# Order of VectorE's steps within a chunk, in the edge loop of both message-passing layers

A Trainium2 kernel in raw Bass, reviewed for correctness before it was run.

## The reference

~~~python
import numpy as np
import jax
import jax.numpy as jnp
def _softmax(x, axis=-1):
    return jax.nn.softmax(x, axis=axis)
def _gelu(x):
    return jax.nn.gelu(x, approximate=True)
def _silu(x):
    return jax.nn.silu(x)
def _sigmoid(x):
    return jax.nn.sigmoid(x)
def _layernorm(x, axis=-1, eps=1e-05):
    m = jnp.mean(x, axis=axis, keepdims=True)
    v = jnp.var(x, axis=axis, keepdims=True)
    return (x - m) / jnp.sqrt(v + eps)
def _scatter_add(tgt, idx, src, axis=0):
    return tgt.at[idx].add(src)
def _segment_sum(src, seg, n):
    return jax.ops.segment_sum(src, seg, n)
kernel_name = 'mk_gnn_preln_d2_gnn_r8_92948c'
def setup_inputs(seed: int=0):
    np.random.seed(seed)
    _w = jnp.asarray
    def _rec_inputs():
        import jax
        import jax.numpy as jnp
        _gk = jax.random.key(seed)
        x = -0.0009044 + 1 * jax.random.normal(jax.random.fold_in(_gk, 1), (12500, 32), jnp.float32)
        src = jax.random.randint(jax.random.fold_in(_gk, 2), (400000,), 0, 12500, jnp.int32)
        dst = jnp.minimum((12500 * jax.random.uniform(jax.random.fold_in(_gk, 3), (400000,)) ** 2.0).astype(jnp.int32), 99999)
        _o = jnp.argsort(dst, stable=True)
        src = src[_o]
        dst = dst[_o]
        edge_attr_16 = 0.000196303 + 1.00016 * jax.random.normal(jax.random.fold_in(_gk, 12), (400000, 16), jnp.float32)
        edge_attr_32 = -9.77346e-05 + 0.999888 * jax.random.normal(jax.random.fold_in(_gk, 13), (400000, 32), jnp.float32)
        return (x, src, dst, edge_attr_16, edge_attr_32)
    x, src, dst, edge_attr_16, edge_attr_32 = _rec_inputs()
    def _L0_gnn_setup():
        import jax, jax.numpy as jnp
        import numpy as np
        N = 6250
        E = 200000
        DN = 32
        DE = 16
        DI = DN + DE
        DH = 2 * DI
        def _linear_params(key, fan_in, fan_out, dtype=jnp.float32):
            k1, k2 = jax.random.split(key)
            bound = 1.0 / np.sqrt(fan_in)
            w = jax.random.uniform(k1, (fan_in, fan_out), dtype, -bound, bound)
            b = jax.random.uniform(k2, (fan_out,), dtype, -bound, bound)
            return (w, b)
        key = jax.random.key(seed)
        ks = jax.random.split(key, 7)
        x = jax.random.normal(ks[0], (N, DN), dtype=jnp.float32)
        edge_index = jax.random.randint(ks[1], (2, E), 0, N, dtype=jnp.int64)
        edge_attr = jax.random.normal(ks[2], (E, DE), dtype=jnp.float32)
        w1a, b1a = _linear_params(ks[3], DI, DH)
        w1b, b1b = _linear_params(ks[4], DH, DH)
        w2a, b2a = _linear_params(ks[5], DN + DH, DI)
        w2b, b2b = _linear_params(ks[6], DI, DN)
        return {'x': x, 'edge_index': edge_index, 'edge_attr': edge_attr, 'w1a': w1a, 'b1a': b1a, 'w1b': w1b, 'b1b': b1b, 'w2a': w2a, 'b2a': b2a, 'w2b': w2b, 'b2b': b2b}
    _L0_gnn_all = _L0_gnn_setup()
    _L0_gnn_in = {k: v for k, v in _L0_gnn_all.items() if k in ('w1a', 'b1a', 'w1b', 'b1b', 'w2a', 'b2a', 'w2b', 'b2b')}
    del _L0_gnn_all
    def _L1_gnn_setup():
        import jax, jax.numpy as jnp
        import numpy as np
        N_NODES = 6250
        N_EDGES = 200000
        D_FEAT = 32
        key = jax.random.key(seed)
        k1, k2, k3, k4 = jax.random.split(key, 4)
        node_feat = jax.random.normal(k1, (N_NODES, D_FEAT), dtype=jnp.float32)
        edge_feat = jax.random.normal(k2, (N_EDGES, D_FEAT), dtype=jnp.float32)
        eps = jnp.zeros((1,), dtype=jnp.float32)
        src = jax.random.randint(k3, (N_EDGES,), 0, N_NODES, dtype=jnp.int64)
        dst = jax.random.randint(k4, (N_EDGES,), 0, N_NODES, dtype=jnp.int64)
        return {'node_feat': node_feat, 'edge_feat': edge_feat, 'eps': eps, 'src': src, 'dst': dst}
    _L1_gnn_all = _L1_gnn_setup()
    _L1_gnn_in = {k: v for k, v in _L1_gnn_all.items() if k in ('eps',)}
    del _L1_gnn_all
    return {'x': x, 'src': src, 'dst': dst, 'edge_attr_16': edge_attr_16, 'edge_attr_32': edge_attr_32, 'L0_gnn_w1a': _L0_gnn_in['w1a'], 'L0_gnn_b1a': _L0_gnn_in['b1a'], 'L0_gnn_w1b': _L0_gnn_in['w1b'], 'L0_gnn_b1b': _L0_gnn_in['b1b'], 'L0_gnn_w2a': _L0_gnn_in['w2a'], 'L0_gnn_b2a': _L0_gnn_in['b2a'], 'L0_gnn_w2b': _L0_gnn_in['w2b'], 'L0_gnn_b2b': _L0_gnn_in['b2b'], 'L1_gnn_eps': _L1_gnn_in['eps']}
def reference(x, src, dst, edge_attr_16, edge_attr_32, L0_gnn_w1a, L0_gnn_b1a, L0_gnn_w1b, L0_gnn_b1b, L0_gnn_w2a, L0_gnn_b2a, L0_gnn_w2b, L0_gnn_b2b, L1_gnn_eps):
    import jax
    import jax.numpy as jnp
    def _L0_gnn_ref(x, edge_index, edge_attr, w1a, b1a, w1b, b1b, w2a, b2a, w2b, b2b):
        import jax, jax.numpy as jnp
        import numpy as np
        N = 6250
        E = 200000
        DN = 32
        DE = 16
        DI = DN + DE
        DH = 2 * DI
        def _linear_params(key, fan_in, fan_out, dtype=jnp.float32):
            k1, k2 = jax.random.split(key)
            bound = 1.0 / np.sqrt(fan_in)
            w = jax.random.uniform(k1, (fan_in, fan_out), dtype, -bound, bound)
            b = jax.random.uniform(k2, (fan_out,), dtype, -bound, bound)
            return (w, b)
        row = edge_index[0]
        col = edge_index[1]
        h = jnp.concatenate([x[row], edge_attr], axis=1)
        h = jnp.maximum(h @ w1a + b1a, 0.0)
        h = h @ w1b + b1b
        s = jax.ops.segment_sum(h, col, num_segments=x.shape[0])
        cnt = jax.ops.segment_sum(jnp.ones((col.shape[0],), x.dtype), col, num_segments=x.shape[0])
        agg = s / jnp.maximum(cnt, 1.0)[:, None]
        h2 = jnp.concatenate([x, agg], axis=1)
        h2 = jnp.maximum(h2 @ w2a + b2a, 0.0)
        return h2 @ w2b + b2b
    def _L1_gnn_ref(node_feat, edge_feat, eps, src, dst):
        import jax, jax.numpy as jnp
        import numpy as np
        N_NODES = 6250
        N_EDGES = 200000
        D_FEAT = 32
        m = jax.nn.relu(node_feat[src] + edge_feat)
        neigh = jax.ops.segment_sum(m, dst, num_segments=node_feat.shape[0])
        return (1.0 + eps[0]) * node_feat + neigh
    edge_index = jnp.stack([src, dst])
    h = jnp.maximum(_layernorm(x, axis=-1), 0.0)
    x = x + _L0_gnn_ref(h, edge_index, edge_attr_16, L0_gnn_w1a, L0_gnn_b1a, L0_gnn_w1b, L0_gnn_b1b, L0_gnn_w2a, L0_gnn_b2a, L0_gnn_w2b, L0_gnn_b2b)
    h = jnp.maximum(_layernorm(x, axis=-1), 0.0)
    x = x + _L1_gnn_ref(h, edge_attr_32, L1_gnn_eps, src, dst)
    return x
_drawn_inputs = setup_inputs
def setup_inputs(seed=0):
    import zlib
    import numpy as np
    out = dict(_drawn_inputs(seed))
    spreads = {}
    factors = {'edge_attr_16': 8.0,
     'L0_gnn_w1a': 8.0,
     'L0_gnn_b1a': 33.149,
     'L0_gnn_w1b': 6.31,
     'L0_gnn_b1b': 51.679,
     'L0_gnn_b2a': 30.821,
     'L0_gnn_b2b': 7.765}
    for name, (base, spread) in spreads.items():
        noise = np.random.default_rng([zlib.crc32(name.encode()), seed]).standard_normal(out[name].shape)
        drawn = base * np.exp(spread * noise) if base else spread * noise
        out[name] = jnp.asarray(drawn.astype(out[name].dtype))
    for name, factor in factors.items():
        out[name] = (out[name] * factor).astype(out[name].dtype)
    return out
~~~

## The kernel before

This version passed the check below.

Parts that the change does not touch are left out, as marked.

~~~python
from collections import namedtuple
from contextlib import ExitStack
import concourse.bass as bass
from concourse import mybir
P = 128
WINDOW = 64
WINDOW_BITS = 6
TILES = 5
CHUNK = TILES * P
SLOTS = 5
ROW_PAD = SLOTS
PIECE_BITS = 4
PICK_SLOTS = (0, 1, 2, 3, 4)
LN_EPS = 1e-5
F32 = mybir.dt.float32
F32R = mybir.dt.float32r
I32 = mybir.dt.int32
ALU = mybir.AluOpType
ACT = mybir.ActivationFunctionType
AX = mybir.AxisListType
Pick = namedtuple("Pick", "slot tile row place")
PICK_TABLE = (Pick(0, 4, 0, 0), Pick(1, 4, 1, 1), Pick(2, 4, 2, 2), Pick(3, 4, 3, 3), Pick(3, 3, 4, 5),
              Pick(4, 4, 5, 4))
PICK_ROWS = len(PICK_TABLE)
LAYER_PICKS = (tuple(pick for pick in PICK_TABLE if pick.tile == TILES - 1), PICK_TABLE)
BATCH_SLOTS = ((0, 1), (2, 3), (4,))
BATCH_OF_SLOT = (0, 0, 1, 1, 2)
# ... lines 28 to 36 left out
def gnn_kernel(nc, x, src_cols, src_picks, dst_cols, dst_rows, edge16, edge32, w1a, b1a, w1b_t, b1b,
               w2a, b2a, w2b, b2b, eps, out):
    N, D = x.shape
    EDGE_ROWS = edge16.shape[1]
    D_EDGE = EDGE_ROWS // TILES
    PICK_ROW = P - D
    CHUNKS = edge16.shape[0]
    H1 = b1a.shape[0]
    H2 = b2a.shape[0]
    NP = 125
    BLOCKS = N // NP
    ITERS = CHUNKS // SLOTS
    SUMS = H1 + 1
    H2C = H2 + 1
    R_PAD = 64
    PSUM_COLS = 512
    LN_BLOCKS = 20
    LN_STEPS = BLOCKS // LN_BLOCKS
    GROUP = P // D
    GROUPS = BLOCKS // GROUP
    STEP_GROUPS = LN_BLOCKS // GROUP
    ROW_SLOTS = 4
    BATCH = 4
    BATCHES = BLOCKS // BATCH
    PAIRS = BATCH // 2
    AHEAD = 3
    PIECE = 1 << PIECE_BITS
    PIECES = -(-BLOCKS // PIECE)
    HIGH_BITS = 12
    OUT_BATCH = 10
    OUT_BATCHES = BLOCKS // OUT_BATCH
    LATE_ENDS = (20, 40, 60, 80, 92, 100)
    PLACES = ITERS * PICK_ROWS
    SUM_COLS = max(N + 2 * WINDOW, P * BLOCKS)
    TURN_SIDE = 32
    SIDES = P // TURN_SIDE
    VECTOR_BATCHES = 4
    TENSOR_BATCHES = OUT_BATCHES - VECTOR_BATCHES
    WIDES = 3
    SPLIT_ROWS = (slice(0, 112), slice(112, NP))
    assert ITERS == NP and SIDES <= TENSOR_BATCHES <= 8
    assert NP * BLOCKS == N and ITERS * SLOTS == CHUNKS and LN_BLOCKS * LN_STEPS == BLOCKS
    assert GROUP * GROUPS == BLOCKS and BATCH * BATCHES == BLOCKS and LN_BLOCKS % BATCH == 0
    assert 1 << WINDOW_BITS == WINDOW and ITERS < P and H2C <= R_PAD and BATCH * H2C <= PSUM_COLS
    assert PIECES >= 3 and STEP_GROUPS == SLOTS and LN_STEPS >= 3 and PIECE <= WINDOW
    assert PIECE * D <= PSUM_COLS and EDGE_ROWS < PICK_ROW
    assert all(end % BATCH == 0 for end in LATE_ENDS) and LATE_ENDS[-1] == BLOCKS and PAIRS * NP <= PSUM_COLS and OUT_BATCH * OUT_BATCHES == BLOCKS
    projected_rows = nc.dram_tensor("projected_rows", [N, H1], F32, kind="Internal").ap()
    hidden_rows = nc.dram_tensor("hidden_rows", [N, D], F32, kind="Internal").ap()
    base_rows = nc.dram_tensor("base_rows", [ITERS, ROW_PAD], I32, kind="Internal").ap()
    base_line = nc.dram_tensor("base_line", [ITERS, SLOTS], F32, kind="Internal").ap()
    owner_rows = nc.dram_tensor("owner_rows", [ITERS, PICK_ROWS, P], F32, kind="Internal").ap()
    far_rows = nc.dram_tensor("far_rows", [ITERS, ROW_PAD], I32, kind="Internal").ap()
    with ExitStack() as ctx:
        def sb(name, shape, dt=F32, scope=None):
            return (scope or ctx).enter_context(nc.sbuf_tensor(name, shape, dt))
        def sem(name):
            return ctx.enter_context(nc.semaphore(name))
# ... lines 95 to 140 left out
        bank = [ctx.enter_context(nc.psum_tensor(f"bank{k}", [P, PSUM_COLS], F32)) for k in range(8)]
# ... lines 142 to 149 left out
        N_MEAN_WEIGHTS = 3
        N_LATE_WEIGHTS = 6
# ... lines 152 to 158 left out
        BATCHES_OF_PICKS = [[[n for n, pick in enumerate(picks) if pick.slot in slots] for slots in BATCH_SLOTS]
# ... lines 160 to 167 left out
        SCRATCH_EDGES = CHUNKS * TILES
        SCRATCH_ROWS = SCRATCH_EDGES + SLOTS * CHUNK
        SCRATCH = SCRATCH_ROWS + 5 * PLACES
# ... lines 171 to 173 left out
        def carve(n):
            first = SCRATCH_ROWS + n * PLACES
            return sums[:, first:first + PLACES]
        picked_source, whole, block_of = (carve(n).bitcast(I32) for n in (0, 1, 2))
        rest, carry = carve(3), carve(4)
        codes = whole.bitcast(F32).rearrange("p (i r) -> p i r", r=PICK_ROWS)
        FIRST_CODES = 4
# ... lines 181 to 183 left out
        ROWS_MOVED = 16 * len(SPLIT_ROWS)
# ... lines 185 to 230 left out
        def mask_high(dve, masked, step, normed, p):
            if normed is not None:
                dve.wait_ge(normed, step + 1)
            if step:
# ... lines 235 to 257 left out
        def prepare(scope):
# ... lines 259 to 289 left out
            N_DIAGONALS = 2 * GROUP
            N_EDGE_WEIGHTS = TILES + 2
            LEAD = 2
            CODE_STEP = LN_STEPS - 2
            TURN_CODES_AFTER = GROUPS - 3
# ... lines 295 to 306 left out
            with nc.Block() as block:
# ... lines 308 to 339 left out
                def _(act):
# ... lines 341 to 362 left out
                    for step in range(LN_STEPS):
                        ahead = step + LEAD
                        for n, g in enumerate(groups_of(step)):
                            copy_turned(g)
                            if g:
                                copy_self(g - 1)
                            if g and by_scalar(g - 1):
                                copy_projected(nc.scalar.copy, act, g - 1, moved_by_scalar)
                            if n == 1 and ahead < LN_STEPS:
                                square(act, squares[ahead % 2], ahead, norm)
                            if n == 3 and ahead < LN_STEPS:
                                root(act, ahead, norm)
                            if n == 3:
# ... lines 376 to 418 left out
                def _(pe):
# ... lines 420 to 428 left out
                    for g in range(GROUPS):
# ... lines 430 to 445 left out
                        if g == TURN_CODES_AFTER - 1:
                            pe.wait_ge(codes_ready, 1)
                            for pick in PICK_TABLE:
                                first = pick.row < FIRST_CODES
                                to = bank[6] if first else bank[7]
                                column = (pick.row if first else pick.row - FIRST_CODES) * P
                                turn_codes = nc.tensor.transpose(to[0:ITERS, column:column + P],
                                                                 codes[:, :, pick.place], ident[:, :])
# ... lines 454 to 456 left out
                def _(dve):
# ... lines 458 to 503 left out
                    for step in range(LN_STEPS):
                        ahead = step + LEAD
                        for n, g in enumerate(groups_of(step)):
                            if ahead < LN_STEPS and n == 0:
                                dve.wait_ge(x_in[ahead], ROWS_MOVED)
                                centre(dve, ahead, norm)
                            if n == 1:
                                mask_high(dve, masked, step, normed, parts)
                            if ahead < LN_STEPS and n == 2:
                                add_squares(dve, squares[ahead % 2], ahead, norm)
                            if ahead < LN_STEPS and n == 3:
                                scale(dve, ahead, norm)
                            if step == CODE_STEP and n == 0:
                                list_picks()
                            if step == CODE_STEP and n == 1:
                                divide()
                            if step == CODE_STEP and n == 2:
                                correct()
                            if step == CODE_STEP and n == 3:
                                encode()
                            if step == CODE_STEP + 1 and n == 2:
                                place()
                            if not by_scalar(g):
                                copy_projected(nc.vector.tensor_copy, dve, g, moved_by_vector)
                    dve.wait_ge(places_ready, 1)
# ... lines 529 to 531 left out
        def sum_near_windows(layer, scope):
# ... lines 533 to 543 left out
            NPICKS = len(picks)
# ... lines 545 to 580 left out
            def batch_hot(b):
                first = PIECES * P * batches[b][0]
                return owner_hot[0:NP, first:first + PIECES * P * len(batches[b])]
            def batch_rows(b):
                return slice(picks[batches[b][0]].row, picks[batches[b][-1]].row + 1)
            def pick_hot(n, j):
                b = BATCH_OF_SLOT[picks[n].slot]
                hots = batch_hot(b).rearrange("p (j s e) -> p j s e", j=PIECES, e=P)
                return hots[:, j, n - batches[b][0], :]
            if layer == 0:
                LOOK, SELECT = 3, 3
# ... lines 592 to 594 left out
            else:
                LOOK, SELECT = 2, 1
# ... lines 597 to 601 left out
            GEN_STEP = (0, 2, 4)
            piece_order = [0, PIECES - 1, *range(1, PIECES - 1)]
            products_of_a_pick = [(j, part) for j in piece_order for part in (part_high, part_low)]
            def picks_of(k):
                return [n for n, pick in enumerate(picks) if pick.slot == k]
            def tiles_in(k):
                return TILES - len(picks_of(k))
            def out_blocks(q):
                return slice(q * OUT_BATCH, (q + 1) * OUT_BATCH)
            picks_ahead = [sum(pick.slot < k - 1 for pick in picks) - (k == 0) if layer == 0
                           else sum(pick.slot < k for pick in picks) for k in range(SLOTS)]
            def at(i, k):
                return (i + k // SLOTS if k // SLOTS else i), k % SLOTS
            with nc.Block(no_gpsimd_drain=True) as block:
# ... lines 616 to 662 left out
                def _(pool):
                    def gathers(k, i, first=False):
                        pool.wait_ge(rectified, SLOTS * i + (k + 1))
                        if not first:
                            pool.wait_ge(indexed, SLOTS * i + (k + 1 - SLOTS))
                            pool.wait_ge(pieces_summed, NPICKS * i + (NPICKS + picks_ahead[k]))
# ... lines 669 to 674 left out
                    for k in range(SLOTS):
                        gathers(k, 0, first=True)
                    with pool.Fori(1, ITERS) as i:
                        for k in range(SLOTS):
                            gathers(k, i)
                @block.tensor
                def _(pe):
                    def sum_pieces(n, i):
                        pe.wait_ge(owners_hot[BATCH_OF_SLOT[picks[n].slot]], i + 1)
                        pe.wait_ge(pieces_placed, NPICKS * i + (n + NPICKS + 1 - since(pick_home, n)))
                        for m, (j, part) in enumerate(products_of_a_pick):
# ... lines 686 to 706 left out
                    def scatter(k, i):
# ... lines 708 to 714 left out
                        last.then_inc(windows, 1)
                    def chunks(i, first=False, last=False):
                        for k in range(SLOTS):
                            if not (last and k + LOOK >= SLOTS):
                                later, slot = at(i, k + LOOK)
                                for n in picks_of(slot):
                                    sum_pieces(n, later)
                            if layer == 0 and not (last and k + 1 >= SLOTS):
                                later, slot = at(i, k + 1)
                                edge_products(slot, later)
                            if layer == 0 and not (last and k + 2 >= SLOTS):
                                later, slot = at(i, k + 2)
                                for n in picks_of(slot):
                                    turn_pick(n, later)
                            if not (first and k == 0):
                                earlier, slot = at(i, k - 1)
                                scatter(slot, earlier)
                    pe.sem_inc(windows, SLOTS)
                    pe.wait_ge(ramps_ready, (layer + 1) * len(ramp))
# ... lines 734 to 743 left out
                    if layer == 0:
# ... lines 745 to 748 left out
                        pe.wait_ge(w_mean_copied, 1)
                    chunks(0, first=True)
                    with pe.Fori(1, ITERS - 1) as i:
                        chunks(i)
# ... lines 753 to 762 left out
                def _(act):
# ... lines 764 to 775 left out
                    def copy_pick(n, i):
                        act.wait_ge(picks_turned, NPICKS * i + (n + NPICKS + 1))
                        slot = picks[n].slot
                        act.wait_ge(multiplied, SLOTS * i + (slot + 1))
                        nc.scalar.copy(edge_t[slot][PICK_ROW:P, :], bank[7][PICK_ROW:P, 0:P]).then_inc(picks_copied, 1)
                    def rectify(k, i):
                        act.wait_ge(windows, SLOTS * i + (k + 1))
                        act.wait_ge(added, SLOTS * i + (k + SLOTS + 1))
                        tiles = TILES
                        if layer == 0 and picks_of(k):
                            tiles = tiles_in(k)
                            act.wait_ge(multiplied, SLOTS * i + (k + SLOTS + 1))
                            nc.scalar.activation(message[k][:, TILES - 1, 0:row],
                                                 bank[edge_home[k]][:, (TILES - 1) * H1:TILES * H1], ACT.Relu)
                        nc.scalar.activation(message[k][:, 0:tiles, 0:row], gathered_rows(k, row)[:, 0:tiles, :],
                                             ACT.Relu).then_inc(rectified, 1)
                    def load_edges(k, i):
                        if layer == 0:
                            act.dma_start(edge_t[k][0:EDGE_ROWS, :],
                                          edge16[bass.ds(SLOTS * i + k, 1), :, :].rearrange("o d e -> (o d) e")
                                          ).then_inc(edge_in[k], 16)
                        else:
                            act.dma_start(edge_r[k][:, :, :],
                                          edge32[bass.ds(SLOTS * i + k, 1), :, :, :].rearrange("o p t d -> (o p) t d")
                                          ).then_inc(edge_in[k], 16)
                    def chunks(i, last=False):
                        for k in range(SLOTS):
                            rectify(k, i)
                            if not last:
                                load_edges(k, i + 1)
                            if layer == 0 and not (last and k + 2 >= SLOTS):
                                later, slot = at(i, k + 2)
                                for n in picks_of(slot):
                                    copy_pick(n, later)
                            if not last:
                                for b in range(len(batches)):
                                    if GEN_STEP[b] == k:
                                        make_hots(b, i + 1)
                    act.sem_inc(rectified, SLOTS)
                    if layer == 0:
                        act.sem_inc(picks_copied, NPICKS)
                        make_hots(0, 0)
                        make_hots(1, 0)
                        act.wait_ge(bounds_ready, 2)
                        nc.scalar.copy(sums[:, SCRATCH_EDGES:SCRATCH_ROWS],
                                       zero_col[:, 0:1].broadcast_to([P, SCRATCH_ROWS - SCRATCH_EDGES])
                                       ).then_inc(cleared_low, 1)
                        for k in range(2):
                            for n in picks_of(k):
                                copy_pick(n, 0)
                        if len(batches) > 2:
                            make_hots(2, 0)
                    else:
                        make_hots(0, 0)
                        make_hots(1, 0)
                        make_hots(2, 0)
                    with act.Fori(0, ITERS - 1) as i:
                        chunks(i)
                    chunks(ITERS - 1, last=True)
                    if layer:
                        act.wait_ge(turned_aside, SIDES + 1)
                        move_rows(act, lambda rows: out_view[rows, aside, :], lambda rows: nodes[rows, aside, :],
                                  stored)
                @block.vector
                def _(dve):
                    def find_extremes():
                        dve.wait_ge(rows_in, ROWS_MOVED * SLOTS)
                        nc.vector.tensor_reduce(low[0:ITERS, :], by_iter[0:ITERS, :, :], AX.X, ALU.min
                                                ).then_inc(extremes, 1)
                        nc.vector.tensor_reduce(high[0:ITERS, :], by_iter[0:ITERS, :, :], AX.X, ALU.max
                                                ).then_inc(extremes, 1)
                        dve.wait_ge(extremes, 2)
                    def find_bounds():
                        nc.vector.memset(low_i[:, :], 0).then_inc(bound_steps, 1)
                        nc.vector.memset(far_n[:, :], 0).then_inc(bound_steps, 1)
                        dve.wait_ge(bound_steps, 2)
                        nc.vector.tensor_copy(low_i[0:ITERS, 0:SLOTS], low[0:ITERS, :]).then_inc(bounds_ready, 1)
                        nc.vector.tensor_tensor(far_i[0:ITERS, 0:SLOTS], high[0:ITERS, :], low[0:ITERS, :],
                                                ALU.subtract).then_inc(bound_steps, 1)
                        dve.wait_ge(bound_steps, 3)
                        nc.vector.tensor_single_scalar(far_n[0:ITERS, 0:SLOTS], far_i[0:ITERS, 0:SLOTS],
                                                       WINDOW_BITS, ALU.arith_shift_right).then_inc(bounds_ready, 1)
                    def find_offsets():
                        dve.wait_ge(bounds_in, 48)
                        dve.wait_ge(destinations_in, 16)
                        nc.vector.tensor_tensor(offsets, destinations[:, :, :],
                                                spread(base_all[:, :], TILES, 2), ALU.subtract).then_inc(offset_ready, 1)
                        dve.wait_ge(offset_ready, 1)
                    def finish_preparation():
                        nc.vector.tensor_reduce(far_max[:, :], fars[:, :], AX.X, ALU.max).then_inc(farthest, 1)
                        dve.wait_ge(late_weights_in, 16 * N_LATE_WEIGHTS)
                        nc.vector.tensor_scalar(one_eps[:, :], eps_col[:, :], 1.0, None, ALU.add)
                        nc.vector.tensor_tensor(self_part[0:NP, :, :], self_part[0:NP, :, :],
                                                spread(bias_self[0:NP, :], BLOCKS, 1), ALU.add)
                        dve.wait_ge(farthest, 1)
                        nc.vector.tensor_copy(far_flag[:, :], far_max[:, :])
                    def select(n, i):
                        pick = picks[n]
                        placed = placed_rows[placed_home[n]]
                        dve.wait_ge(pieces_summed, NPICKS * i + (n + NPICKS + 1))
                        dve.wait_ge(picked, NPICKS * i + (n + NPICKS + 1 - since(placed_home, n)))
                        nc.vector.scalar_tensor_tensor(
                            out=placed[:, :, :], in0=spread(window_f[:, 0:PIECE], D, 2),
                            scalar=places_flat[:, bass.ds(PICK_ROWS * i + pick.place, 1)],
                            in1=bank[pick_home[n]][:, 0:PIECE * D].rearrange("p (b f) -> p b f", f=D),
                            op0=ALU.is_equal, op1=ALU.mult).then_inc(pieces_placed, 1)
                        dve.wait_ge(pieces_placed, NPICKS * i + (n + NPICKS + 1))
                        if layer == 0:
                            dve.wait_ge(picks_turned, NPICKS * i + (n + NPICKS + 1 - since(wide_home, n)))
                            rows = wide_rows[wide_home[n]][:, PICK_ROW:P]
                        else:
                            dve.wait_ge(rectified, SLOTS * i + (pick.slot + 1))
                            rows = gathered_rows(pick.slot, row)[:, pick.tile, :]
                        nc.vector.tensor_reduce(rows, placed[:, :, :].rearrange("p b f -> p f b"),
                                                AX.X, ALU.add).then_inc(picked, 1)
                    def mark(k, i):
                        dve.wait_ge(windows, SLOTS * i + (k + 1))
                        nc.vector.tensor_tensor(
                            onehot[k][:, :, :], spread(ramp[ramp_home[k]], TILES, 1),
                            spread(offsets[:, bass.ds(SLOTS * i + k, 1), :].rearrange("p o t -> p (o t)"),
                                   WINDOW, 2), ALU.is_equal).then_inc(hot, 1)
                    def add_edges(k, i):
                        dve.wait_ge(gather_in[k], 16 * tiles_in(k) * i + 16 * tiles_in(k))
                        if layer == 0:
                            dve.wait_ge(multiplied, SLOTS * i + (k + SLOTS + 1))
                            tiles = tiles_in(k)
                            other = bank[edge_home[k]][:, 0:tiles * H1].rearrange("p (t n) -> p t n", n=H1)
                        else:
                            dve.wait_ge(edge_in[k], 16 * i + 16)
                            dve.wait_ge(picked, NPICKS * i + (picks_of(k)[-1] + NPICKS + 1))
                            tiles = TILES
                            other = edge_r[k][:, :, :]
                        rows = gathered_rows(k, row)[:, 0:tiles, :]
                        nc.vector.tensor_tensor(rows, rows, other, ALU.add).then_inc(added, 1)
                    def add_window(k, i):
                        base = dve.value_load(bases[0:1, bass.ds(ROW_PAD * i + k, 1)], min_val=0, max_val=N - 1)
                        dve.wait_ge(windows, SLOTS * i + (k + SLOTS + 1))
                        dve.wait_ge(summed, SLOTS * i + (k + SLOTS))
                        nc.vector.tensor_tensor(sums[0:width, bass.ds(base, WINDOW)],
                                                sums[0:width, bass.ds(base, WINDOW)],
                                                bank[window_home[k]][0:width, 0:WINDOW],
                                                ALU.add).then_inc(summed, 1)
                    def chunks(i, first=False, last=False):
                        for k in range(SLOTS):
                            if not (first and k < 2):
                                earlier, slot = at(i, k - 2)
                                add_window(slot, earlier)
                            mark(k, i)
                            add_edges(k, i)
                            if not last:
                                nc.vector.tensor_copy(
                                    index[k][:, :],
                                    sources[:, bass.ds(SLOTS * i + (k + SLOTS), 1), :].rearrange("p o t -> p (o t)")
                                    ).then_inc(indexed, 1)
                            if not (last and k + SELECT >= SLOTS):
                                later, slot = at(i, k + SELECT)
                                for n in picks_of(slot):
                                    select(n, later)
                    for home in ramp:
                        nc.vector.tensor_copy(ramp[home], window_f[:, :]).then_inc(ramps_ready, 1)
                    dve.sem_inc(added, SLOTS)
                    dve.sem_inc(summed, SLOTS)
                    dve.sem_inc(pieces_placed, NPICKS)
                    dve.sem_inc(picked, NPICKS)
                    if layer == 0:
                        find_extremes()
                        find_bounds()
                    else:
                        nc.vector.scalar_tensor_tensor(out=nodes[0:NP, :, :], in0=hidden[0:NP, :, :],
                                                       scalar=one_eps[0:NP, 0:1], in1=nodes[0:NP, :, :],
                                                       op0=ALU.mult, op1=ALU.add)
                    if layer == 0:
                        dve.wait_ge(w_mean_made, 1)
                        nc.vector.tensor_copy(w_mean[0:SUMS, 0:H2], bank[window_home[1]][0:SUMS, 0:H2]
                                              ).then_inc(w_mean_copied, 1)
                        find_offsets()
                    for k in range(SELECT):
                        for n in picks_of(k):
                            select(n, 0)
                    if layer == 0:
                        dve.wait_ge(cleared_low, 1)
                    chunks(0, first=True)
                    if layer == 0:
                        finish_preparation()
                    with dve.Fori(1, ITERS - 1) as i:
                        chunks(i)
                    chunks(ITERS - 1, last=True)
                    for k in (SLOTS - 2, SLOTS - 1):
                        add_window(k, ITERS - 1)
                    dve.wait_ge(summed, SLOTS * ITERS + SLOTS)
                    def turn_side(side):
                        rows = slice(side * TURN_SIDE, (side + 1) * TURN_SIDE)
                        across = sums[0:D, side * TURN_SIDE * BLOCKS:(side + 1) * TURN_SIDE * BLOCKS].rearrange(
                            "f (p b) -> f b p", b=BLOCKS)[:, aside, :]
                        nc.vector.transpose(turned_sums[rows, :, :], across).then_inc(turned_aside, 1)
                    def join(q):
                        b = out_blocks(q)
                        dve.wait_ge(turned, q + 1)
                        nc.vector.tensor_tensor(nodes[0:NP, b, :], nodes[0:NP, b, :],
                                                bank[q][0:NP, 0:OUT_BATCH * D].rearrange("p (b n) -> p b n", n=D),
                                                ALU.add).then_inc(joined, 1)
                    if layer:
                        for side in range(SIDES):
                            turn_side(side)
                            join(side)
                        dve.wait_ge(turned_aside, SIDES)
                        nc.vector.tensor_tensor(nodes[0:NP, aside, :], nodes[0:NP, aside, :], turned_sums[0:NP, :, :],
                                                ALU.add).then_inc(turned_aside, 1)
                        for q in range(SIDES, TENSOR_BATCHES):
                            join(q)
        def sum_far_windows(layer):
            width, row, table = (SUMS, H1, projected_rows) if layer == 0 else (D, D, hidden_rows)
            staged, edge_in, multiplied = far_staged, far_edge_in, far_multiplied
            gather_in = gathers_in[0]
            near = [TILES - sum(pick.slot == k for pick in LAYER_PICKS[0]) for k in range(SLOTS)]
            gathers_done = [16 * ITERS * (near[k] + TILES * layer) for k in range(SLOTS)]
            far_onehot = messages[:, TILES:2 * TILES, 0:WINDOW]
            added, moved, hot, window = far_added, far_moved, far_hot, far_window
            def clear(*used):
                for s in used:
                    nc.sync.sem_clear(s)
                nc.all_engine_barrier()
            def chunk_messages(i, k):
                chunk = SLOTS * i + k
                with nc.Block() as block:
                    @block.sync
                    def _(sp):
                        sp.dma_start(index[0][:, :], src_cols[:, bass.ds(chunk, 1), :].rearrange("p o t -> p (o t)")
                                     ).then_inc(staged, 16)
                        if layer == 0:
                            sp.dma_start(edge_t[0][0:EDGE_ROWS, :], edge16[bass.ds(chunk, 1), :, :].rearrange(
                                "o d e -> (o d) e")).then_inc(edge_in, 16)
                        else:
                            sp.dma_start(edge_r[0][:, :, :], edge32[bass.ds(chunk, 1), :, :, :].rearrange(
                                "o p t d -> (o p) t d")).then_inc(edge_in, 16)
                    @block.gpsimd
                    def _(pool):
                        pool.wait_ge(staged, 16)
                        for t in range(TILES):
                            pool.indirect_dma_start(
                                gathered_rows(0, row)[:, t, :], None, table,
                                bass.IndirectOffsetOnAxis(ap=index[0][:, t:t + 1], axis=0)
                            ).then_inc(gather_in[k], 16)
                    @block.tensor
                    def _(pe):
                        if layer == 0:
                            pe.wait_ge(edge_in, 16)
                            nc.tensor.matmul(bank[0][:, 0:TILES * H1], edge_t[0][0:EDGE_ROWS + 1, :],
                                             w_edge[0:EDGE_ROWS + 1, :, :].rearrange("p t n -> p (t n)"),
                                             start=True, stop=True).then_inc(multiplied, 1)
                    @block.scalar
                    def _(act):
                        act.wait_ge(added, 1)
                        nc.scalar.activation(message[0][:, :, 0:row], gathered_rows(0, row), ACT.Relu)
                    @block.vector
                    def _(dve):
                        nc.vector.tensor_copy(far_offset[:, :], offsets[:, bass.ds(chunk, 1), :].rearrange(
                            "p o t -> p (o t)"))
                        dve.wait_ge(gather_in[k], 16 * TILES * i + (gathers_done[k] + 16 * TILES))
                        if layer == 0:
                            dve.wait_ge(multiplied, 1)
                            other = bank[0][:, 0:TILES * H1].rearrange("p (t n) -> p t n", n=H1)
                        else:
                            dve.wait_ge(edge_in, 16)
                            other = edge_r[0][:, :, :]
                        nc.vector.tensor_tensor(gathered_rows(0, row), gathered_rows(0, row), other,
                                                ALU.add).then_inc(added, 1)
                clear(staged, edge_in, multiplied, added)
            def add_window(base, w):
                with nc.Block() as block:
                    @block.vector
                    def _(dve):
                        nc.vector.tensor_scalar(far_offset[:, :], far_offset[:, :], float(-WINDOW), None,
                                                ALU.add).then_inc(moved, 1)
                        dve.wait_ge(moved, 1)
                        nc.vector.tensor_tensor(far_onehot, spread(window_f[:, :], TILES, 1),
                                                spread(far_offset[:, :], WINDOW, 2), ALU.is_equal).then_inc(hot, 1)
                        dve.wait_ge(window, 1)
                        first = nc.s_assert_within(base + w * WINDOW, 0, N - 1 + WINDOW)
                        nc.vector.tensor_tensor(sums[0:width, bass.ds(first, WINDOW)],
                                                sums[0:width, bass.ds(first, WINDOW)],
                                                bank[3][0:width, 0:WINDOW], ALU.add)
                    @block.tensor
                    def _(pe):
                        pe.wait_ge(hot, 1)
# ... lines 1061 to 1066 left out
            with nc.If(some > 0):
                with nc.Fori(0, ITERS) as i:
                    for k in range(SLOTS):
# ... lines 1070 to 1073 left out
                        with nc.Fori(1, last + 1) as w:
                            add_window(base, w)
                if layer:
                    with nc.Block() as block:
# ... lines 1078 to 1082 left out
        def update_nodes(scope):
# ... lines 1084 to 1102 left out
            LATE_STEPS = len(LATE_ENDS)
# ... lines 1104 to 1106 left out
            SPLIT_AFTER = 6
# ... lines 1108 to 1113 left out
            TURN, OUTPUT = AHEAD, AHEAD + 2
# ... lines 1115 to 1276 left out
def kernel(**inputs):
# ... lines 1278 to 1297 left out
    args = [nc.dram_tensor(f"in_{k}", v.shape, _mybir.dt.from_np(v.dtype), kind="ExternalInput").ap()
            for k, v in arrays.items()]
    out = nc.dram_tensor("out_0", a["x"].shape, F32, kind="ExternalOutput").ap()
# ... lines 1301 to 1304 left out
~~~

## The change

In each chunk, VectorE now adds the edge terms to the gathered rows and refreshes the gather indices first. After that it folds the window from two chunks earlier into `sums` and builds the one-hot for the current chunk. This raises `added` and `indexed` earlier, so ScalarE can rectify and GpSimd can start the next gathers sooner. The arithmetic and every semaphore count stay the same.

~~~diff
--- before.py
+++ after.py
@@ -916,18 +916,18 @@
                                                 bank[window_home[k]][0:width, 0:WINDOW],
                                                 ALU.add).then_inc(summed, 1)
                     def chunks(i, first=False, last=False):
                         for k in range(SLOTS):
-                            if not (first and k < 2):
-                                earlier, slot = at(i, k - 2)
-                                add_window(slot, earlier)
-                            mark(k, i)
                             add_edges(k, i)
                             if not last:
                                 nc.vector.tensor_copy(
                                     index[k][:, :],
                                     sources[:, bass.ds(SLOTS * i + (k + SLOTS), 1), :].rearrange("p o t -> p (o t)")
                                     ).then_inc(indexed, 1)
+                            if not (first and k < 2):
+                                earlier, slot = at(i, k - 2)
+                                add_window(slot, earlier)
+                            mark(k, i)
                             if not (last and k + SELECT >= SLOTS):
                                 later, slot = at(i, k + SELECT)
                                 for n in picks_of(slot):
                                     select(n, later)
~~~

## The check

The check is the build for the chip, then a run in the instruction-level simulator with its race detector on. The run must end, and the outputs must be finite and agree with the reference within bounds. The ways it can end:

A. it passes
B. a data race: two accesses to the same memory (SBUF, PSUM or DRAM) that nothing orders, a PSUM bank conflict among them
C. a semaphore race: a wait that different increments can meet, or an increment or clear that is not ordered with a wait and can change what the wait sees
D. deadlock or hang: instructions wait on each other for ever, whether the build finds the cycle, the simulator stops, or the run times out
E. NaN or inf turns up in an output or on the way
F. wrong values: finite, but they differ from the reference by more than the check allows
G. a read of memory that was never written or still holds another tile's data, or an access out of bounds
H. the build refuses the kernel: no space, an operand or instruction that the hardware rules do not allow, or a check of the builder such as low-precision accumulation
I. the chip stops the program with an error

## The review, before the run

The instructions and their wait values are unchanged. Only VectorE's program order moves, from `add_window(k-2)`, `mark(k)`, `add_edges(k)`, index copy to `add_edges(k)`, index copy, `add_window(k-2)`, `mark(k)`. `hot` and `summed` therefore imply more than before. `added` and `indexed` no longer imply that `mark(k)` and `add_window(k-2)` are done.

**What `add_edges(k, i)` loses.** It used to run behind two waits on `windows`: scatter(k-2, i) and scatter(k, i-1). The previous step's `add_window(k-3)` already covers the second. Of these two, only scatter(k-2, i) can newly overlap. It reads `message[k-2]` and `onehot[k-2]` and writes a window bank. `add_edges(k)` touches `gathered_rows(k)`, and either the edge bank behind `multiplied` or `edge_r[k]` behind `edge_in`. These are disjoint.

**Index buffer.** The copy into `index[k]` still follows `dve.wait_ge(gather_in[k], ...)` in `add_edges(k)`, so the gather that reads the old indices has landed. The next gather still waits for `indexed` and `rectified`.

**ScalarE starting earlier.** `rectify` has its own `act.wait_ge(windows, SLOTS * i + (k + 1))` for reuse of `message[k]`, so it does not lean on `mark`. `load_edges` stays behind `rectify`.

**One-hot.** `mark` keeps its own `windows` wait before it overwrites `onehot[k]`. TensorE's scatter body is not shown. `hot` is raised by `mark` and should be waited on there, as the far path does with `pe.wait_ge(hot, 1)`. If scatter used only `rectified`, this move would expose it. This is the place that deserves the least trust.

**PSUM banks.** The Trainium skill's PSUM page says that two engines on one bank and quadrant collide even at different columns, so new overlaps matter. In layer 0, `added(k)` lets ScalarE run `rectify(k)` and `copy_pick(k+2)`. TensorE may then reach `edge_products(k+2)` while VectorE is still in `add_window(k-2)` or `mark(k)`.
- An edge product fills 5·96 = 480 of 512 columns, so a 64-column ramp cannot live in that bank.
- A pick bank is full, at 16·32 = 512 columns.
- Bank 7 takes `turn_pick(k+2)`, which could already overlap `mark(k)` in the version that passed. A full-height ramp there would have collided before.
- The ramp therefore most likely shares window banks. Their users are scatter, `add_window` and `mark`, and the VectorE order of the last two is unchanged.
- A window bank that is time-shared with an edge bank is possible in the hidden home tables but unlikely.

**Deadlock, layer 0.** `add_edges(k)` needs `edge_products(k)`, issued in TensorE step k-1 ahead of scatter(k-2). That product needs `copy_pick(k)`, which follows `rectify(k-2)` and hence `added(k-2)`. It also needs `turn_pick(k)`, fed by `select(k)` in VectorE step k-3. TensorE must first finish scatter(k-3), which needs `hot(k-3)` and at most `summed(k-4)`; VectorE produced the latter in step k-2. Nothing here needs `hot(k)` or `summed(k-2)`.

**Deadlock, layer 1.** `gathers(k, i)` waits for picks of slots below k. The last of these is summed in TensorE step k-3, since `LOOK` is 2. `select(k)` runs in VectorE step k-1 before `add_edges(k)`, whose `picked` wait is explicit.

**First and last trips.** Edge product 0 has to come from the TensorE prologue, and TensorE's step 0 has no scatter, so blocking on `add_edges(0, 0)` ahead of `mark(0, 0)` closes no cycle. Slots 3 and 4 of the last trip are still drained by the two trailing `add_window` calls. Each loop still gives 625 increments each of `hot`, `added` and `summed`, besides the seeds of `added` and `summed`, and 620 of `indexed`.

**Numerics and legality.** Windows are added to `sums` in the same order, guarded by the same `summed` wait. Values are identical, with no new operands, shapes or allocations. `offsets`, `bases` and the ramps are written before the loop as before.

Chances: A 0.90, B 0.05, C 0.01, D 0.02, E 0.005, F 0.005, G 0.005, H 0.003, I 0.002.

Forecast: A.

## The result

The version passed the check. It also gave the right result on a Trainium2 chip.

## An earlier try

An earlier version of this change failed with a data race:

~~~text
PsumBankConflict: PSUM bank conflict (core 0): DVE READ(bank3) and the earlier PE WRITE(bank3) both use PSUM bank 3, partitions 0-31, and nothing orders them: the earlier instruction is PE instruction #164 and engine DVE is only synchronized with PE instructions through #157. Two engines may not access one 2048-byte PSUM bank within the same 32-partition quadrant at the same time, reads included and whether or not their bytes overlap (here partitions 0-96 on PE and 0-127 on DVE): the bank is one single-ported RAM per partition and the hardware does not arbitrate. On trn2 the NEFF runs to completion and NRT reports TRAINIUM_NC_ERROR_TYPE_PSUM_COLLISION (NRT_EXEC_COMPLETED_WITH_ERR, code 1004), a colliding read can return corrupted data and a colliding Activation or DVE write is mostly dropped; measured for every pairing of a PE write, an Activation read or write and a DVE read or write in one block, clean across quadrants and across banks. Order the two with a semaphore wait, or put them on different banks. (neuron-cc's scheduler fences such pairs, in a pass concourse does not run; Tile serializes the accesses to each PSUM bank.)
[cut]
~~~

From that version to this one:

~~~diff
--- before.py
+++ after.py
@@ -911,35 +911,32 @@
                         base = dve.value_load(bases[0:1, bass.ds(ROW_PAD * i + k, 1)], min_val=0, max_val=N - 1)
                         dve.wait_ge(windows, SLOTS * i + (k + SLOTS + 1))
                         dve.wait_ge(summed, SLOTS * i + (k + SLOTS))
                         nc.vector.tensor_tensor(sums[0:width, bass.ds(base, WINDOW)],
                                                 sums[0:width, bass.ds(base, WINDOW)],
                                                 bank[window_home[k]][0:width, 0:WINDOW],
                                                 ALU.add).then_inc(summed, 1)
                     def chunks(i, first=False, last=False):
                         for k in range(SLOTS):
-                            mark(k, i)
                             add_edges(k, i)
                             if not last:
                                 nc.vector.tensor_copy(
                                     index[k][:, :],
                                     sources[:, bass.ds(SLOTS * i + (k + SLOTS), 1), :].rearrange("p o t -> p (o t)")
                                     ).then_inc(indexed, 1)
-                            if layer == 0 and not (first and k < 2):
+                            if not (first and k < 2):
                                 earlier, slot = at(i, k - 2)
                                 add_window(slot, earlier)
+                            mark(k, i)
                             if not (last and k + SELECT >= SLOTS):
                                 later, slot = at(i, k + SELECT)
                                 for n in picks_of(slot):
                                     select(n, later)
-                            if layer and not (first and k < 2):
-                                earlier, slot = at(i, k - 2)
-                                add_window(slot, earlier)
                     for home in ramp:
                         nc.vector.tensor_copy(ramp[home], window_f[:, :]).then_inc(ramps_ready, 1)
                     dve.sem_inc(added, SLOTS)
                     dve.sem_inc(summed, SLOTS)
                     dve.sem_inc(pieces_placed, NPICKS)
                     dve.sem_inc(picked, NPICKS)
                     if layer == 0:
                         find_extremes()
                         find_bounds()
~~~

## Which parts matter

Each of these was run through the same check:

- the change without its part at lines 920 to 923 (from `if not (first and k < 2):`) of the kernel before: failed with a data race ("RaceCondition: Single-core race (core 0) / WRITE(hidden) without proper synchronization with prior op WRITE(hidden) which is DVE instruction #89, but this WRITE is only synchronized with DVE instructions through #87. / Prior Instruction I-1840 : DVE TensorTensor wait:S[windows0]>=1 out=[dt.float32@hidden_set:[[3200, 128], [1, 320]]] in=[dt.float32@bank4_set+448:[[512, 128], [0, 5], [1, 64]], dt.float32@destinations_set:[[3125, 128], [1, 5], [0, 64]]] op=AluOpType.is_equal  update:S[hot0]++1")
- the change without its part at lines 930 to 930 (from `if not (last and k + SELECT >= SLOTS):`) of the kernel before: deadlocked ("DeadlockException: Deadlock detected! / simulate(): machine quiescent with 5 timeline(s) still parked — deadlock: /   core 0 I-1139: parked on SemWait { wait: SyncWait { sync_type: semaphore, id: 182, ant_name: Some("hot0"), wait_mode: sem_ge_imm, wait_value: Some(1), wait_reg: None }, receive_overhead_ns: 12 }")

## Why

The change moves VectorE work only. Each slot step now runs `add_edges(k, i)`, the index copy, `add_window` for slot k-2, and then `mark(k, i)`. It holds because the one order that `mark` depends on is kept, and because `add_edges` depends on neither of the two steps that now follow it.

**The ramp's PSUM bank.** `mark(k)` reads `ramp[ramp_home[k]]`. A run with a part left out prints this read as 64 columns from column 448 of bank4, on 128 partitions. The earlier try failed on bank3, with VectorE reading partitions 0-127 and TensorE writing 0-96. Those 97 rows match `SUMS = H1 + 1` with H1 = 96, the height of a layer 0 window.

In layer 0 the earlier try differs from this version only in running `mark` before `add_edges`, the index copy and `add_window`. `add_edges` comes ahead of `add_window` in both, and `select` comes after it in both. So `mark` is the read that had lost its order. The Trainium skill's PSUM page explains why separate columns do not help: a collision goes by bank and quadrant.

The counts show which wait matters. `windows` is seeded with 5. Take k = 3, i = 1:
- `mark` waits for `SLOTS * i + (k + 1)` = 9, which is scatter(3, 0).
- The previous step's `add_window(0, 1)` waits for 11, which is scatter(0, 1).
- `add_window(1, 1)` waits for 12, which is scatter(1, 1).

Placed first, `mark` is ordered only through 11. A conflict with scatter(k-1) would exist in the passing version too, so scatter(k-2) is the one left unordered. The wait inside `add_window(k-2)` is the fence for `mark(k)`, in addition to its own job. In the first trip k < 2 skips it, and no scatter for slot k-2 exists yet.

**`onehot[k]`.** With lines 920 to 923 kept and the new lines also present, each chunk had `mark` twice, and `add_window` twice wherever it is not skipped. The race detector stopped on a write to `hidden` that was not ordered with a prior one, which it prints as a `mark` with `wait:S[windows0]>=1`; the later write fits the second `mark` of that chunk. Program order on VectorE was not enough between the two writes. With a single `mark` per chunk, the wait on `windows` separates a rewrite of `onehot[k]` from the previous trip's scatter of that slot.

**`hot`.** With the insertion at line 930 left out, neither step ran. A waiter parked on `hot0` at value 1. `mark` raises `hot` once per chunk, so with no seed the value 1 is `mark(0, 0)`. TensorE's `chunks(0, first=True)` reaches scatter(0, 0) in its step k = 1. The increment it would need belongs in VectorE's step k = 0, and there it is missing. So the near path does wait for `mark` before it goes on. That this wait sits inside `scatter` fits the code but is not printed.

**`add_edges` earlier.** It has its own waits on `gather_in[k]`, on `multiplied` in layer 0, and on `edge_in[k]` and `picked` in layer 1. `rectify` has its own `act.wait_ge(windows, SLOTS * i + (k + 1))`. The index copy still follows the wait on `gather_in[k]`. The passing run shows that the new order closes no cycle and leaves no unordered pair that the detector saw.

**Not settled.** The home tables and the scatter body are not printed. Layer 1 of the earlier try, where `add_window` came even later, is not reported past the layer 0 conflict. Moving `add_edges` alone, with `mark` left between it and the index copy, is not run. No timing is shown.

## On a chip

This version also gave the right result on a Trainium2 chip, so the result itself is not left open. By the Trainium skill's PSUM page, a bank collision depends on two engines overlapping in time and the hardware does not arbitrate, so a clean chip run alone would not prove the order; the evidence for it is the waits in the code and the race detector's pass. Whether the new order is faster on the chip is shown by nothing here.

## The review in hindsight

The forecast was right. The deciding step was "The ramp therefore most likely shares window banks. Their users are scatter, `add_window` and `mark`, and the VectorE order of the last two is unchanged." The earlier try's conflict on bank3 fits a ramp in a window bank, and it shows that the order kept here matters. The printed ramp read at columns 448 to 511 also agrees with the column argument, since an edge product of 480 columns would overlap it.

One flaw is real. The review noted that the order was unchanged but did not say what the order does. The shown waits were enough for that. `mark(k)` waits only for the scatter five chunks back, while `add_window(k-2)` waits for scatter(k-2). Without the latter, `mark` would read a bank that TensorE may be writing. That pair was the delicate place.

The review gave its least trust to whether scatter waits on `hot`. That was a fair doubt, and the parked wait on `hot0` answers most of it, though the message does not name the waiting engine. The list of users of the window banks also leaves out the `w_mean` copy from `bank[window_home[1]]`, which is harmless because it stands before the chunk loop behind `w_mean_made`.

## What to carry to other kernels

When instructions of one engine are reordered, list for each moved instruction the waits that earlier instructions did for it, and compare their values with its own wait. A wait written for one access may be the only fence for a later access to the same PSUM bank, even at other columns. Do not count on program order within VectorE to separate two writes of one buffer; look for the semaphore between them.
